# A change to a kernel

A Trainium2 kernel in raw Bass for eight cores. Each change is traced through the code before it is run; then its result is given, and at the end why.

## The inputs

From the reference program:

~~~python
kernel_name = 'mk_macaron_d1_jaxref_2048_098491'
def setup_inputs(seed: int = 0):
    np.random.seed(seed)
    _w = jnp.asarray
    def _L0_attn_setup():
        import jax, jax.numpy as jnp
        import numpy as np
        EMBED_DIM = 2048
        NUM_HEADS = 32
        HEAD_DIM = EMBED_DIM // NUM_HEADS
        BATCH = 2
        SEQ_LEN = 2048
        key = jax.random.key(seed)
        ks = jax.random.split(key, 5)
        scale = 1.0 / np.sqrt(EMBED_DIM)
        x = jax.random.normal(ks[0], (BATCH, SEQ_LEN, EMBED_DIM), dtype=jnp.float32)
        Wq = jax.random.normal(ks[1], (EMBED_DIM, EMBED_DIM), dtype=jnp.float32) * scale
        Wk = jax.random.normal(ks[2], (EMBED_DIM, EMBED_DIM), dtype=jnp.float32) * scale
        Wv = jax.random.normal(ks[3], (EMBED_DIM, EMBED_DIM), dtype=jnp.float32) * scale
        Wo = jax.random.normal(ks[4], (EMBED_DIM, EMBED_DIM), dtype=jnp.float32) * scale
        return {'x': x, 'Wq': Wq, 'Wk': Wk, 'Wv': Wv, 'Wo': Wo}
    _L0_attn_in = _L0_attn_setup()
    def _L0_ffn_setup():
        import jax, jax.numpy as jnp
        import numpy as np
        EPS = 1e-05
        NUM_BITS = 8
        def _round_ste(x):
            return x + jax.lax.stop_gradient(jnp.round(x) - x)
        def _clamp_ste(x, lo=-1.0, hi=1.0):
            return x + jax.lax.stop_gradient(jnp.clip(x, lo, hi) - x)
        def ternary_quantize(w):
            scale = jnp.maximum(jnp.mean(jnp.abs(w)), EPS)
            q = _clamp_ste(_round_ste(w / scale))
            return scale * q
        def quantized_relu2(x, num_bits=NUM_BITS, eps=EPS):
            x = jnp.square(jax.nn.relu(x))
            xmax = jnp.maximum(jnp.max(x, axis=-1, keepdims=True), eps)
            num_steps = 2 ** num_bits - 1
            return _round_ste(x / xmax * num_steps) / num_steps * xmax
        key = jax.random.key(seed)
        k1, k2, k3 = jax.random.split(key, 3)
        B, S, D = (4, 2048, 2048)
        H = 4 * D
        std = 0.5 * D ** (-0.5)
        x = jax.random.normal(k1, (B, S, D), dtype=jnp.float32)
        c_fc = jax.random.normal(k2, (D, H), dtype=jnp.float32) * std
        c_proj = jax.random.normal(k3, (D, H), dtype=jnp.float32) * std
        return {'x': x, 'c_fc': c_fc, 'c_proj': c_proj}
    _L0_ffn_in = _L0_ffn_setup()
    _d = {
        "L0_attn_x": _L0_attn_in["x"],
        "L0_attn_Wq": _L0_attn_in["Wq"],
        "L0_attn_Wk": _L0_attn_in["Wk"],
        "L0_attn_Wv": _L0_attn_in["Wv"],
        "L0_attn_Wo": _L0_attn_in["Wo"],
        "L0_ffn_c_fc": _L0_ffn_in["c_fc"],
        "L0_ffn_c_proj": _L0_ffn_in["c_proj"],
    }
    _x0 = _d["L0_attn_x"]
    _d["L0_attn_x"] = jax.random.normal(jax.random.fold_in(jax.random.key(seed), 1), (8, 2048, 2048), dtype=_x0.dtype)
    del _x0
    return _d
~~~

## The kernel

This version passes the check below. Parts that the changes do not touch are left out, as marked.

~~~python
import numpy as np
import concourse.bass as bass
import concourse.mybir as mybir
from concourse.bass_utils import run_bass_kernel_spmd
from concourse.alu_op_type import AluOpType as OP
F32 = mybir.dt.float32
BF16 = mybir.dt.bfloat16
FP16 = mybir.dt.float16
FP8 = mybir.dt.float8e4
AF = mybir.ActivationFunctionType
AX = mybir.AxisListType
S = 2048
D = 2048
H = 8192
LN_EPS = 1e-5
T_EPS = 1e-5
NELEM_W = float(D * H)
MAGIC = 12582912.0
RND = 8388608.0
KB = 1024
NBANK = 6
TQ = 3
def piece_val(k):
    if k < 64:
        return 16 * (k // 4 + 1)
    if k < 68:
        return 16 * 16
    return 16 * (k // 4 - 1)
class Ffn:
    def __init__(self, nc, tag, before=None):
        self.tag = tag
        self.first = tag == "A"
        def sem(name):
            return nc.alloc_semaphore(f"{tag}_{name}")
        self.v0 = 0 if self.first else 128
        self.u0 = 0 if self.first else 16
        self.h0 = 0 if self.first else 2
        if self.first:
            self.yT = [sem(f"yT{i}") for i in range(4)]
            self.ul = [sem(f"ul{i}") for i in range(2)]
            self.w1ld = [sem(f"w1ld{i}") for i in range(3)]
            self.xm_t = sem("xm_t")
            self.xm_rq = sem("xm_rq")
            self.xm_sq = sem("xm_sq")
            self.xm_d = sem("xm_d")
            self.xm_b = sem("xm_b")
            self.xm_ev = sem("xm_ev")
            self.z1 = sem("z1")
            self.z2 = sem("z2")
            self.z3 = sem("z3")
# ... lines 51 to 57 stand in the diff
            self.mm2 = sem("mm2")
            self.ev2 = sem("ev2")
        else:
            self.yT, self.ul, self.w1ld = before.yT, before.ul, before.w1ld
            self.xm_t, self.xm_rq, self.xm_sq = before.xm_t, before.xm_rq, before.xm_sq
            self.xm_d, self.xm_b, self.xm_ev = before.xm_d, before.xm_b, before.xm_ev
            self.z1, self.z2, self.z3 = before.z1, before.z2, before.z3
        if self.first:
            self.wuld = [sem(f"wuld{i}") for i in range(6)]
            self.rx = [sem(f"rx{i}") for i in range(2)]
            self.vl = [sem(f"vl{i}") for i in range(3)]
        else:
            self.wuld, self.rx = before.wuld, before.rx
            self.vl = before.vl + [sem(f"vl{i}") for i in range(3, 7)]
        self.tT = sem("tT")
        self.wpe = sem("wpe")
        self.wsb = sem("wsb")
        self.wad = sem("wad")
        self.wrl = sem("wrl")
        self.wmx = sem("wmx")
        self.wust = [sem(f"wust{i}") for i in range(4)]
        self.sS = sem("sS")
        self.swd = sem("swd")
        self.swp = sem("swp")
        if not self.first:
            self.swst = [sem(f"swst{i}") for i in range(3)]
        self.vpe = sem("vpe")
        self.vsb = sem("vsb")
        self.vev = sem("vev")
        self.rst = [sem(f"rst{i}") for i in range(2)]
    def pairs1(self):
        return 16 if self.first else 32
    def blocks(self):
        return (2, 3) if self.first else (0, 1, 2, 3)
    def item0(self):
        return 64 if self.first else 0
    def bank1(self, role, n, xy):
        return 2 * ((role + (3 if self.first else 0) - n) % 4) + xy
    def bank2(self, role, m, xy):
        return 2 * ((role - m) % 4) + xy
    def w1slot(self, i):
        return (1, 0, 2)[i % 3] if self.first else i % 3
# ... lines 100 to 102 left out
        before = 0 if self.first else (160, 192, 160)[self.w1slot(i)]
        return before + sum(32 if self.w1raw(k) else 16
                            for k in range(i + 1) if self.w1slot(k) == self.w1slot(i))
    def wulot(self, wi):
        return wi if wi < 2 else 2 + (wi - 2) % 4
    def wucount(self, wi):
        before = 0 if self.first else (16, 16, 224, 224, 208, 208)[self.wulot(wi)]
        return before + (16 if wi < 2 else 16 * ((wi - 2) // 4 + 1))
    def vlcount(self, w):
        k = len(self.vl)
        before = 0 if self.first or w % k > 2 else (608, 592, 592)[w % k]
        return before + 16 * (w // k + 1)
RA, RB, RC, RD = 0, 1, 2, 3
# ... lines 116 to 146 left out
def build_program():
    nc = bass.Bass("TRN2", target_bir_lowering=False)
    x_h = nc.dram_tensor("x", [S, D], F32, kind="ExternalInput").ap()
    cfc_h = nc.dram_tensor("cfc", [16, 128, 8192], F32, kind="ExternalInput").ap()
    cpj_h = nc.dram_tensor("cpj", [16, 128, 8192], F32, kind="ExternalInput").ap()
# ... lines 152 to 155 left out
    w2d = nc.dram_tensor("w2d", [28, 128, 8192], FP8).ap()
    u_d = nc.dram_tensor("u_d", [64, 128, 1024], FP16).ap()
    uw_d = nc.dram_tensor("uw_d", [4, 32, 128, 1024], FP16).ap()
    x1d = nc.dram_tensor("x1d", [S, D], F32).ap()
# ... lines 160 to 174 left out
    O_ACC = 76 * KB
    O_W = 140 * KB
# ... lines 177 to 190 left out
    acc = at("acc", [128, 8 * 2048], F32, O_ACC)
# ... lines 192 to 208 left out
    tq = [at(f"tq{i}", [128, 4096], FP8, O_W + (20 + 4 * i) * KB) for i in range(TQ)]
# ... lines 210 to 243 left out
    A = Ffn(nc, "A")
    Cc = Ffn(nc, "C", A)
    sem = nc.alloc_semaphore
# ... lines 247 to 254 left out
    s_tq = sem("tq")
    s_t3 = sem("t3")
    s_q2st = [sem(f"q2st{i}") for i in range(3)]
    s_tst = [sem(f"tst{i}") for i in range(TQ)]
# ... lines 259 to 409 left out
    def pe_mm2_slab(te, kp, dp):
        i2 = kp * 4 + dp
        te.wait_ge(s_sign2, 8 * (i2 + 1))
        for tc in range(8):
# ... lines 414 to 420 left out
            else:
                te.wait_ge(A.ev2, n2 - NBANK + 1)
            for jl in range(16):
                if dp == 0 and tc == 0:
# ... lines 425 to 430 left out
    def pe_w2_pair(te, F, m, mid):
# ... lines 432 to 444 left out
        for k, (op, role, fresh) in enumerate(SLOTS):
            wi = m * 7 + k
            for xy in range(2):
                if xy == 0:
                    te.wait_ge(F.wuld[F.wulot(wi)], F.wucount(wi))
                if k == 0 and xy == 0:
# ... lines 451 to 456 left out
                    elif m == 1:
                        te.wait_ge(A.ev2, 128)
                if k == 1:
# ... lines 460 to 463 left out
                    else:
                        te.wait_ge(A.ev2, 126)
# ... lines 466 to 471 left out
                if k == 3:
# ... lines 473 to 476 left out
                    else:
                        te.wait_ge(A.ev2, 126)
# ... lines 479 to 489 left out
                for c in range(16):
                    ins = te.matmul(bank(b), held(op, c, xy),
                                    wu[F.wulot(wi)][:, c * 512:(c + 1) * 512],
# ... lines 493 to 497 left out
    def pe_mean(te, wi, b):
        te.wait_ge(s_part, wi + 1)
        te.matmul(ps[:, b * 512:b * 512 + 1], onesf[:], col(V_PART + wi),
                  start=True, stop=True).then_inc(s_tot, 1)
    def pe_ffn(te, F):
        first = F.first
# ... lines 504 to 540 left out
        if first:
            for kp in range(4):
                for dp in range(4):
                    pe_mm2_slab(te, kp, dp)
                    if kp == 0 and dp == 0:
                        pe_xmax_transpose(te, F, 1, 0)
                    if kp == 0 and dp == 2:
# ... lines 548 to 666 left out
    def act_mean(se, k, wi, p):
        se.wait_ge(s_wld[k % 4], piece_val(k))
        if wi == 1 and p == 0:
# ... lines 670 to 675 left out
        se.activation(out=out[:], in_=piece(k)[:], func=AF.Abs, bias=0.0, scale=1.0,
                      accum_out=pmat[:, p:p + 1]).then_inc(s_wfree, 1)
# ... lines 678 to 693 left out
        se.activation(out=wp2[k % 3][:], in_=wp2[k % 3][:], func=AF.Identity,
                      bias=col(V_PMAGIC), scale=col(V_INV + 1)).then_inc(s_r, 1)
    def act_sign2(se, k):
        i2 = k // 8
        se.wait_ge(s_r, 64 + k + 1)
        if k % 8 == 0:
# ... lines 700 to 703 left out
            if i2 >= 3:
                se.wait_ge(A.mm2, 8 * (i2 - 2))
                se.wait_ge(s_tq, 3 * ((i2 - 3) // 2 + 1))
# ... lines 707 to 710 left out
        se.activation(out=qs2[i2 % 3][:, (k % 8) * 1024:(k % 8 + 1) * 1024], in_=wp2[k % 3][:],
                      func=AF.Sign, bias=col(V_NMAGIC), scale=1.0,
                      saturate=False).then_inc(s_sign2, 1)
# ... lines 714 to 720 left out
        se.activation(out=us[w % 3][:, (n % 2) * 512:(n % 2 + 1) * 512], in_=bank(n % NBANK),
                      func=AF.Relu, bias=0.0, scale=1.0).then_inc(A.relu, 1)
# ... lines 723 to 732 left out
        se.activation(out=sb1[q][:], in_=bank(F.bank1(role, n, xy)), func=AF.Copy, bias=0.0,
                      scale=1.0).then_inc(F.wsb, 1)
    def act_w1_relu(se, F, n, q):
# ... lines 736 to 745 left out
        if k < 3:
            se.wait_ge(F.wad, 6 * n + q + 1)
            src = sb1[(0, 1, 2, 3, 4, 5)[q]][:]
        else:
            se.wait_ge(F.wpe, 14 * n + 13 + xy)
            src = bank(F.bank1(RA, n, xy))
        se.activation(out=us[jl][:, half * 512:(half + 1) * 512], in_=src, func=AF.Relu,
                      bias=0.0, scale=1.0).then_inc(F.wrl, 1)
    def act_w2_copy(se, F, m, q):
# ... lines 755 to 757 left out
        if m >= 1:
            se.wait_ge(F.vev, 14 * (m - 1) + q + 1)
        elif q == 0:
            if F.first:
                se.wait_ge(s_q2st[1], q2count(13))
                se.wait_ge(s_tq, 21)
                se.wait_ge(s_t3, 7)
                for i in (0, 1, 3):
                    se.wait_ge(F.wust[i], 16 * 16)
            else:
                for i in range(4):
                    se.wait_ge(F.wust[i], 16 * 32)
        role = (RA, RC, RA)[k]
        se.activation(out=sb2[q][:], in_=bank(F.bank2(role, m, xy)), func=AF.Copy, bias=0.0,
                      scale=1.0).then_inc(F.vsb, 1)
    def act_square(se, F, v):
        se.wait_ge(F.z1, F.v0 + v + 1)
        se.activation(out=zz[v % 2][:], in_=zz[v % 2][:], func=AF.Square, bias=0.0,
                      scale=1.0).then_inc(F.z2, 1)
    def act_xmax_sqrt(se, F, h):
        se.wait_ge(F.xm_rq, F.h0 + h + 1)
        se.activation(out=col(V_SQ + h * 8, 8), in_=col(V_RQ + h * 8, 8), func=AF.Sqrt,
                      bias=0.0, scale=1.0).then_inc(F.xm_sq, 1)
    def act_xmax_spread(se, F, h):
        se.wait_ge(F.xm_b, F.h0 + h + 1)
        lo = spread_bank(F, h)
        se.activation(out=mb[h][:], in_=ps[:, lo * 512:lo * 512 + 1024], func=AF.Copy, bias=0.0,
                      scale=1.0).then_inc(F.xm_ev, 1)
    def act_ln1(se, h, half):
        j = h * 2 + half
        se.wait_ge(s_lv, 8 + j + 1)
        se.activation(out=col(V_STD + half * 4, 4), in_=col(V_VAR + half * 4, 4), func=AF.Sqrt,
                      bias=0.0, scale=1.0).then_inc(s_ls, 1)
    def act_norm1(se, half):
        se.wait_ge(s_lc, half + 3)
        se.wait_ge(A.vpe, 4 if half == 0 else 14 * 7 + 10)
        for q in range(2):
            t = 8 + half * 4 + q
            se.activation(out=ynat(t), in_=acw[:, q * 2048:(q + 1) * 2048], func=AF.Identity,
                          bias=col(V_NB + LATE + half * 4 + q),
                          scale=col(V_RS + LATE + half * 4 + q)).then_inc(s_yn, 1)
    def act_xr(se, t):
# ... lines 800 to 807 stand in the diff
    def act_norm1_early(se, t):
        if t == 0:
            se.wait_ge(s_lc, 2)
            se.wait_ge(A.vpe, 14 * 6)
        se.wait_ge(s_xr[t % 2], 16 * (t // 2 + 1))
        se.activation(out=ynat(t), in_=xr[t % 2][:], func=AF.Identity, bias=col(V_NB + t),
                      scale=col(V_RS + t)).then_inc(s_yn, 1)
    def act_w1_pair(se, F, n, fill):
        for q in range(6):
            act_w1_copy(se, F, n, q)
            if q % 2:
                fill(q // 2)
        for q in range(8):
            act_w1_relu(se, F, n, q)
            if q % 2:
                fill(3 + q // 2)
    def act_w2_pair(se, F, m, squares):
        for q in range(6):
            act_w2_copy(se, F, m, q)
            if q % 2:
                squares(q // 2)
        for q in range(3, 7):
            squares(q)
    def act_ffn(se, F):
        first = F.first
        if first:
            for t in range(64):
                act_mean(se, t, 0, t)
                if t in (11, 21, 31, 41):
                    j = (t - 11) // 10
                    se.wait_ge(s_lv, j + 1)
                    se.activation(out=col(V_STD, 2), in_=col(V_VAR, 2), func=AF.Sqrt,
                                  bias=0.0, scale=1.0).then_inc(s_ls, 1)
            for u in ORD:
                act_sign(se, 64 + u, u)
            for s in range(16):
                for t in range(8):
                    if t % 2 == 0 and s < 15:
                        u = (s + 1) * 4 + ORD[t // 2]
                        act_sign(se, 64 + u, u)
                    if s in LN_SLABS and t == 7:
                        j = 4 + LN_SLABS.index(s)
                        se.wait_ge(s_lv, j + 1)
                        se.activation(out=col(V_STD, 2), in_=col(V_VAR, 2), func=AF.Sqrt,
                                      bias=0.0, scale=1.0).then_inc(s_ls, 1)
                    act_relu(se, s * 8 + t)
        else:
            for n in range(16):
                act_w1_pair(se, F, n, lambda p: None)
        v = 0
        p = 0
        k2 = 0
        for s in range(16):
            n = s if first else 16 + s
            if s == 2:
                act_xmax_sqrt(se, F, 0)
            def fill(q, s=s):
                nonlocal v, p, k2
                if s == 4 and q == 4:
                    act_xmax_spread(se, F, 0)
                if 6 <= s < 14 and q == 2:
                    act_square(se, F, v)
                    act_square(se, F, v + 1)
                    v += 2
                if first and q in (0, 3, 4, 5, 6) and p < 64:
                    act_mean(se, 128 + p, 1, p)
                    p += 1
                if first and s >= 14 and q in (0, 3, 4, 5, 6):
                    act_round2(se, k2)
                    act_sign2(se, k2)
                    k2 += 1
            act_w1_pair(se, F, n, fill)
        if first:
            steps = z_steps()
            for i2 in range(16):
                if i2 == 1:
                    act_xmax_sqrt(se, F, 1)
                if i2 == 3:
                    act_xmax_spread(se, F, 1)
                for t in range(8):
# ... lines 888 to 893 stand in the diff
                        k2 += 1
                    if i2 == 15 and t == 6:
                        act_ln1(se, 0, 0)
            act_ln1(se, 0, 1)
        pairs = 4 * len(F.blocks())
        late = 0
        early = 0
        for m in range(pairs):
            if not first and m == 2:
                act_xmax_sqrt(se, F, 1)
            todo = w2_items(len(F.blocks()), m)
            def squares(q):
                nonlocal v, late, early
                for _ in range(late):
                    act_square(se, F, v)
                    v += 1
# ... lines 910 to 915 stand in the diff
                if first and m >= 6 and q >= 3:
                    act_norm1_early(se, early)
                    if early < 6:
                        act_xr(se, early + 2)
                    early += 1
            act_w2_pair(se, F, m, squares)
            if first and m % 4 == 3:
                act_ln1(se, 1, m // 4)
                act_norm1(se, m // 4)
            if first and m == 3:
# ... lines 926 to 932 stand in the diff
            r = n * 4 + p
            se.wait_ge(s_wst[r % 2], 16 * (r // 2 + 1))
            se.activation(out=wb[n % 2][:, p * 2048:(p + 1) * 2048], in_=wst[r % 2][:],
                          func=AF.Copy, bias=0.0, scale=1.0).then_inc(s_cva, 1)
    def act_gram(se):
        for q in range(2):
            se.wait_ge(A.rst[q], 128)
        for n, (kind, cg, i, c0, w, eng) in enumerate(GT):
            if kind == "main" and i == 0 and cg in (1, 2):
                act_conv(se, cg - 1, (A.vpe, 14 * 8))
            if eng == "A":
                se.wait_ge(g_pe, n + 1)
                se.activation(out=G16[:, i * 2048 + c0:i * 2048 + c0 + w], in_=bank(n % 8, w),
                              func=AF.Copy, bias=0.0,
                              scale=(1.0 / 128 if kind == "main" else 1.0)).then_inc(g_evA, 1)
    def act_attn(se):
        act_gram(se)
        act_conv(se, 2, (p_ev, 16))
        act_conv(se, 3, (p_ev, 32))
        act_conv(se, 4, (p_ev, 48))
        act_conv(se, 5, (p_ev, 64))
        for ec in range(16):
            se.wait_ge(sc_mx, ec + 1)
            se.activation(out=wsm[:, ec * 2048:(ec + 1) * 2048],
                          in_=ps[:, (ec % 2) * 2048:(ec % 2 + 1) * 2048], func=AF.Exp,
                          bias=col(V_NM + ec), scale=16.0,
                          accum_out=col(V_SUM + ec)).then_inc(sc_exp, 1)
            if ec == 4:
                act_conv(se, 6, (sc_pe, 4))
            if ec == 8:
                act_conv(se, 7, (sc_pe, 8))
        for n in range(64):
            se.wait_ge(m_pe, n + 1)
            fc = n % 16
            se.activation(out=Mm[fc // 8][:, (fc % 8) * 2048 + (n // 16) * 512:
                                          (fc % 8) * 2048 + (n // 16 + 1) * 512],
                          in_=bank(n % 8), func=AF.Copy, bias=0.0, scale=1.0).then_inc(m_ev, 1)
        for n in range(64):
            se.wait_ge(n_pe, n + 1)
            se.activation(out=Nm[:, n * 512:(n + 1) * 512], in_=bank(n % 8), func=AF.Copy,
                          bias=0.0, scale=1.0).then_inc(n_ev, 1)
# ... lines 974 to 990 left out
        ve.reciprocal(out=rs, in_=std)
        ve.drain()
        ve.tensor_mul(out=tt, in0=rs, in1=rs)
        ve.drain()
        ve.tensor_mul(out=tt, in0=tt, in1=var)
        ve.drain()
        ve.tensor_scalar(out=tt, in0=tt, scalar1=-0.5, scalar2=1.5, op0=OP.mult, op1=OP.add)
        ve.drain()
        ve.tensor_mul(out=rs, in0=rs, in1=tt)
        ve.drain()
        mean = vec[:, V_MV + 2 * c:V_MV + 2 * (c + n)].rearrange("p (n k) -> p n k", k=2)[:, :, 0]
        return ve.scalar_tensor_tensor(out=col(V_NB + o, n), in0=mean, scalar=-1.0, in1=rs,
                                       op0=OP.mult, op1=OP.mult)
    def dve_aggr(ve, c, b):
        ve.bn_aggr(out=vec[:, V_MV + 2 * c:V_MV + 2 * c + 2], in_=bst[:, b * 24:(b + 1) * 24])
    def dve_var(ve, c, n):
        var = vec[:, V_MV + 2 * c:V_MV + 2 * (c + n)].rearrange("p (n k) -> p n k", k=2)[:, :, 1]
        return ve.tensor_scalar(out=col(V_VAR + c, n), in0=var, scalar1=LN_EPS, scalar2=None,
                                op0=OP.add)
# ... lines 1010 to 1030 left out
    def dve_mean(ve, wi):
        ve.wait_ge(s_wfree, 64 if wi == 0 else 192)
        ve.tensor_reduce(out=col(V_PART + wi), in_=pmat[:], axis=AX.X, op=OP.add).then_inc(s_part, 1)
    def dve_scale(ve, wi):
        ve.wait_ge(s_tot, wi + 1)
        sb = col(V_SB + wi)
        ve.tensor_scalar(out=sb, in0=mean_at(wi), scalar1=1.0 / NELEM_W,
                         scalar2=T_EPS, op0=OP.mult, op1=OP.max)
        ve.drain()
        ve.reciprocal(out=col(V_INV + wi), in_=sb)
        ve.drain()
        if wi == 0:
# ... lines 1043 to 1060 left out
        ve.tensor_scalar(out=piece(k)[:], in0=piece(k)[:], scalar1=col(V_INV + u // 64),
                         scalar2=MAGIC, op0=OP.mult, op1=OP.add).then_inc(s_r, 1)
# ... lines 1063 to 1071 left out
    def mean_at(wi):
        b = 6 if wi == 0 else A.bank1(RD, 13, 0)
# ... lines 1074 to 1089 left out
        ve.tensor_tensor(out=sb1[own][:], in0=bank(F.bank1(role, n, xy)), in1=sb1[own][:],
                         op=OP.add).then_inc(F.wad, 1)
    def dve_w1_max(ve, F, n, q):
# ... lines 1093 to 1096 left out
        if k < 3:
            ve.wait_ge(F.wad, 6 * n + q + 1)
            src = sb1[q][:]
        else:
            ve.wait_ge(F.wrl, 8 * n + q + 1)
            src = bank(F.bank1(RA, n, xy))
        if n % 16 == 0 and q in (0, 2):
            i = ve.tensor_scalar(out=m, in0=src, scalar1=0.0, scalar2=None, op0=OP.max)
        else:
            ve.wait_ge(F.wmx, 8 * n + q)
            i = ve.tensor_tensor(out=m, in0=src, in1=m, op=OP.max)
# ... lines 1108 to 1126 left out
        ve.tensor_tensor(out=out, in0=x, in1=y, op=OP.subtract).then_inc(F.tT, 1)
# ... lines 1128 to 1141 left out
        ve.tensor_tensor(out=s1, in0=a21, in1=a22, op=OP.add, saturate=False).then_inc(F.swd, 1)
        ve.wait_ge(F.swd, 2 * i + 1)
        ve.tensor_tensor(out=s2, in0=s1, in1=a11, op=OP.subtract,
                         saturate=False).then_inc(F.swd, 1)
        ve.tensor_tensor(out=s3, in0=a11, in1=a21, op=OP.subtract,
                         saturate=False).then_inc(F.swp, 1)
        ve.wait_ge(F.swd, 2 * i + 2)
        ve.wait_ge(F.swp, 2 * i + 1)
        ve.tensor_tensor(out=a21, in0=a12, in1=s2, op=OP.subtract,
                         saturate=False).then_inc(F.swp, 1)
    def dve_tq(ve, pr, q):
        s0, s1 = qs2[(2 * pr) % 3], qs2[(2 * pr + 1) % 3]
        b11, b21 = s0[:, 0:4096], s0[:, 4096:8192]
        b12, b22 = s1[:, 0:4096], s1[:, 4096:8192]
        if q == 0:
            ve.wait_ge(s_sign2, 8 * (2 * pr + 1) + 4)
            x, y = b12, b11
            if pr:
                ve.wait_ge(s_tst[0], 32 * pr)
        if q == 1:
            ve.wait_ge(s_sign2, 8 * (2 * pr + 2))
            ve.wait_ge(s_tq, 3 * pr + 1)
            x, y = b22, tq[0][:]
        if q == 2:
            ve.wait_ge(s_tq, 3 * pr + 2)
            x, y = b21, tq[1][:]
        if pr == 0:
            ve.wait_ge(s_wfree, 192)
        elif q:
            ve.wait_ge(s_tst[q], 16 * pr)
        ve.tensor_tensor(out=tq[q][:], in0=x, in1=y, op=OP.subtract, saturate=False).then_inc(s_tq, 1)
# ... lines 1173 to 1176 left out
        ve.tensor_reduce(out=mx, in_=ps[:, lo * 512:lo * 512 + 1024].rearrange("p (t k) -> p t k", k=128),
                         axis=AX.X, op=OP.max)
        ve.drain()
        ve.tensor_mul(out=m2, in0=mx, in1=mx)
        ve.drain()
        ve.tensor_scalar(out=m2, in0=m2, scalar1=col(V_EPSQ), scalar2=None, op0=OP.max)
        ve.drain()
        ve.reciprocal(out=rq, in_=m2)
        ve.drain()
        ve.tensor_scalar(out=rq, in0=rq, scalar1=255.0, scalar2=None,
                         op0=OP.mult).then_inc(F.xm_rq, 1)
# ... lines 1188 to 1190 left out
        ve.reciprocal(out=tt, in_=sq)
        ve.drain()
        ve.tensor_mul(out=tt, in0=tt, in1=rq)
        ve.drain()
        ve.tensor_add(out=tt, in0=tt, in1=sq)
        ve.drain()
        ve.tensor_scalar(out=tt, in0=tt, scalar1=0.5, scalar2=None, op0=OP.mult)
# ... lines 1198 to 1203 left out
        ve.tensor_scalar(out=col(V_SC + h * 8, 8), in0=col(V_M2 + h * 8, 8), scalar1=col(V_C),
                         scalar2=None, op0=OP.mult)
# ... lines 1206 to 1224 left out
        ve.tensor_tensor(out=zz[v % 2][:].rearrange("p (k c) -> p k c", c=512),
                         in0=ld[:].rearrange("p (k c) -> p k c", c=512), in1=m,
                         op=OP.mult).then_inc(F.z1, 1)
# ... lines 1228 to 1245 left out
        ve.tensor_scalar(out=aP[g % 2][:, jl * 1024:(jl + 1) * 1024], in0=zz[v % 2][:],
                         scalar1=RND, scalar2=RND, op0=OP.add,
                         op1=OP.subtract).then_inc(F.z3, 1)
    def dve_s(ve, F, rr, q):
# ... lines 1250 to 1255 left out
        if q == 0:
            ve.wait_ge(F.z3, F.v0 + F.item0() + 16 * (rr + 1))
            if rr == 0 and F.first:
                ve.wait_ge(A.mm2, 120)
                ve.wait_ge(s_tq, 24)
# ... lines 1261 to 1271 left out
        if q == 2:
            if rr == 0 and F.first:
                ve.wait_ge(s_sign2, 128)
                ve.wait_ge(s_tst[0], 256)
# ... lines 1276 to 1279 left out
        ve.tensor_tensor(out=out, in0=x, in1=y, op=op).then_inc(F.sS, 1)
    def dve_ev2(ve, kp, dp, tc):
        n2 = (kp * 4 + dp) * 8 + tc
        ve.wait_ge(A.mm2, n2 + 1)
        a = acc[:, tc * 2048 + dp * 512:tc * 2048 + (dp + 1) * 512]
        if n2 == 0:
            ve.wait_ge(A.wrl, 8 * 16)
        if kp == 0:
            ve.tensor_scalar(out=a, in0=bank(PLAIN2[n2 % NBANK]), scalar1=col(V_SC + tc),
                             scalar2=None, op0=OP.mult).then_inc(A.ev2, 1)
            return
        ve.wait_ge(A.ev2, n2 - 31)
        if kp == 2:
            ve.wait_ge(A.xadd, n2 - 63)
        ve.scalar_tensor_tensor(out=a, in0=bank(PLAIN2[n2 % NBANK]), scalar=col(V_SC + tc),
                                in1=a, op0=OP.mult, op1=OP.add).then_inc(A.ev2, 1)
        if kp == 3:
            ve.wait_ge(A.ev2, n2 + 1)
            ve.bn_stats(out=bst[:, tc * 24 + dp * 6:tc * 24 + dp * 6 + 6], in_=a)
    def dve_xadd(ve, b):
        dp, tc = b // 8, b % 8
        a = acc[:, tc * 2048 + dp * 512:tc * 2048 + (dp + 1) * 512]
        ve.wait_ge(A.xl[b % 2], 16 * (b // 2 + 1))
        ve.wait_ge(A.ev2, 33 + b)
        ve.tensor_tensor(out=a, in0=a, in1=xq[b % 2][:], op=OP.add).then_inc(A.xadd, 1)
    def dve_w2_ev(ve, F, m, e):
        xy = e % 2
        rr, np_ = m // 2, m % 2
        tbi, kg = rr // 2, rr % 2
        k = (0, 1, 2, 0, 1, 2, 3)[e // 2]
        tile = xy + (0, 2, 0, 2)[k]
        n = 2 * np_ + (0, 1, 1, 0)[k]
        a = acw[:, tile * 2048 + n * 512:tile * 2048 + (n + 1) * 512]
        sc = col(V_SC + F.blocks()[tbi] * 4 + tile)
        if e < 6:
            ve.wait_ge(F.vsb, 6 * m + e + 1)
            if kg == 0 and e == 0:
                ve.wait_ge(F.rx[np_], 16 * (F.h0 + tbi + 1))
            if kg == 1:
                ve.wait_ge(F.vev, 14 * (m - 2) + 8 + e + 1)
            src = sb2[e][:]
        else:
            ve.wait_ge(F.vpe, 14 * m + e + 1)
            if e < 12:
                ve.wait_ge(F.vev, 14 * m + e - 6 + 1)
            elif kg == 1:
                ve.wait_ge(F.vev, 14 * (m - 2) + e + 1)
            src = bank(F.bank2((RB, RA, RC, RA)[e // 2 - 3], m, xy))
        ve.scalar_tensor_tensor(out=a, in0=src, scalar=sc, in1=a, op0=OP.mult,
                                op1=OP.add).then_inc(F.vev, 1)
        if F.first and kg == 1 and e >= 6:
            ve.wait_ge(F.vev, 14 * m + e + 1)
            ve.bn_stats(out=bst[:, tile * 24 + n * 6:tile * 24 + n * 6 + 6], in_=a)
# ... lines 1333 to 1349 left out
    def dve_ffn(ve, F):
        first = F.first
# ... lines 1352 to 1421 left out
        if first:
            steps = z_steps()
            for i2 in range(16):
                kp, dp = i2 // 4, i2 % 4
                if i2 == 1:
                    dve_xmax(ve, F, 1)
                if i2 == 2:
                    dve_xmax_root(ve, F, 1)
                    dve_out_scale(ve, 1)
                for tc in range(8):
                    step = i2 * 8 + tc
                    if held and held[0][1] <= step - 2:
                        dve_round_a(ve, F, held.pop(0)[0])
                    if step in steps:
                        if len(held) == 2:
                            dve_round_a(ve, F, held.pop(0)[0])
                        dve_z(ve, F, v)
                        held.append((v, step))
                        v += 1
                    if i2 % 2 == 0 and tc == 6:
                        dve_tq(ve, i2 // 2, 0)
                    if i2 % 2 and tc in ((1, 4) if i2 < 15 else (0, 1)):
                        dve_tq(ve, i2 // 2, 1 if tc < 2 and (tc == 0 or i2 < 15) else 2)
                    if i2 == 15 and tc == 4:
                        dve_s(ve, F, 0, 0)
                    dve_ev2(ve, kp, dp, tc)
                    if 32 <= step < 96 and step % 2 == 0:
                        dve_xadd(ve, (step - 32) // 2)
                    if i2 == 15:
                        if tc == 3:
                            dve_ln1_stats(ve, 0, 0)
                        if tc == 7:
                            dve_ln1_stats(ve, 1, 4)
                            dve_s(ve, F, 0, 1)
                            dve_s(ve, F, 0, 2)
                            dve_s(ve, F, 0, 3)
                            dve_ln1_chain(ve, 0, 0)
                            dve_ln1_chain(ve, 0, 1)
        blocks = len(F.blocks())
        held = 0
        for m in range(4 * blocks):
            rr = m // 2
            if not first and m == 3:
                dve_xmax_root(ve, F, 1)
                dve_out_scale(ve, 1)
            todo = w2_items(blocks, m)
# ... lines 1468 to 1475 stand in the diff
                for _ in range(held):
                    dve_z(ve, F, v)
                    v += 1
                if m % 2 and rr + 1 < 2 * blocks:
                    if i == 4:
                        dve_s(ve, F, rr + 1, 0)
                        dve_s(ve, F, rr + 1, 1)
                    if i == 6:
                        dve_s(ve, F, rr + 1, 2)
                        dve_s(ve, F, rr + 1, 3)
            if first and m % 4 == 3:
                dve_ln1_stats(ve, m // 4, 0)
                dve_ln1_chain(ve, 1, m // 4)
                dve_norm1(ve, m // 4)
    def dve_gram(ve):
        ve.wait_ge(s_yn, 12)
        for q in range(2):
            ve.wait_ge(A.rst[q], 128)
        for n, (kind, cg, i, c0, w, eng) in enumerate(GT):
            if eng != "D":
                continue
            ve.wait_ge(g_pe, n + 1)
            o = i * 2048 + c0
            if kind == "main":
                ve.scalar_tensor_tensor(out=G16[:, o:o + 128], in0=bank(n % 8, 128), scalar=1.0 / 128,
                                        in1=identf[:], op0=OP.mult, op1=OP.mult,
                                        accum_out=col(V_DG + i))
                ve.drain()
                ins = ve.scalar_tensor_tensor(out=G16[:, o:o + 128], in0=bank(n % 8, 128),
                                              scalar=1.0 / 128, in1=offm[:], op0=OP.mult, op1=OP.mult)
                if w > 128:
                    ins = ve.tensor_scalar(out=G16[:, o + 128:o + w],
                                           in0=ps[:, (n % 8) * 512 + 128:(n % 8) * 512 + w],
                                           scalar1=1.0 / 128, scalar2=None, op0=OP.mult)
                    ve.drain()
            else:
                ins = ve.tensor_copy(out=G16[:, o:o + w], in_=bank(n % 8, w))
            ins.then_inc(g_evD, 1)
    def dve_attn(ve):
        dve_gram(ve)
        for n in range(64):
# ... lines 1517 to 1590 left out
            dve_rstd(ve, 0, 1, t % 2).then_inc(s_lc, 1)
            if t == 13:
                dve_w1_s(ve, Cc, 0)
        dve_w1_t(ve, Cc, 0, 2)
        dve_w1_t(ve, Cc, 0, 3)
    def vector_program(ve):
        ve.memset(onesf[:], 1.0)
        ve.memset(col(V_NMAGIC), -MAGIC)
        ve.memset(col(V_PMAGIC), MAGIC)
        ve.wait_ge(s_const, 16)
        ve.tensor_copy(out=identh[:], in_=identf[:])
        ve.tensor_scalar(out=offm[:], in0=identf[:], scalar1=-1.0, scalar2=1.0, op0=OP.mult,
                         op1=OP.add)
        ve.drain()
        ve.nop().then_inc(s_cst2, 1)
        dve_ffn(ve, A)
        dve_attn(ve)
        dve_ffn(ve, Cc)
    def pool_u(gp, w):
        gp.wait_ge(A.relu, 2 * (w + 1))
        gp.dma_start(out=u_d[w], in_=us[w % 3][:]).then_inc(A.ust[w % 3], 16)
    def pool_uw(gp, F, n, jl):
        h = 1 if F.first else n // 16
        jc = (n % 16) * 4 + jl
        gp.wait_ge(F.wrl, 8 * n + 5 + jl)
        dst = uw_d[2 * h:2 * h + 2, jc // 2, :, (jc % 2) * 512:(jc % 2 + 1) * 512]
        gp.dma_start(out=dst.rearrange("b p c -> p b c"),
                     in_=us[jl][:].rearrange("p (b c) -> p b c", c=512)).then_inc(F.wust[jl], 16)
    def pool_q2(gp, i2):
        kp, np_, odd = i2 // 4, (i2 % 4) // 2, i2 % 2
        gp.wait_ge(s_sign2, 8 * (i2 + 1))
        to = w2d[(kp // 2 * 2 + np_) * 7:(kp // 2 * 2 + np_) * 7 + 7]
        c = (kp % 2) * 4096
        q = qs2[i2 % 3]
        if not odd:
            gp.dma_start(out=to[0][:, c:c + 4096], in_=q[:, 0:4096]).then_inc(s_q2st[i2 % 3], 16)
            gp.dma_start(out=to[3][:, c:c + 4096], in_=q[:, 4096:8192]).then_inc(s_q2st[i2 % 3], 16)
        else:
            gp.dma_start(out=to[5][:, c:c + 4096], in_=q[:, 4096:8192]).then_inc(s_q2st[i2 % 3], 16)
            pr = i2 // 2
            gp.wait_ge(s_tq, 3 * pr + 1)
# ... lines 1632 to 1642 stand in the diff
        slab = w1[F.w1slot(i)]
        if not F.first:
# ... lines 1645 to 1650 stand in the diff
    def pool_ffn(gp, F, dst):
        n = 0
        if F.first:
            for s in range(16):
                gp.wait_ge(s_sign, 4 * (s + 1))
                gp.dma_start(out=w1d[s][:, 0:8192], in_=qs[s % 2][:]).then_inc(s_qst[s % 2], 16)
                if s == 15:
                    pool_w1_s(gp, F, 0)
                for jl in range(4):
                    pool_u(gp, s * 4 + jl)
        for n in range(F.pairs1()):
            if n < 15:
                pool_w1_s(gp, F, n + 1)
            for jl in range(4):
                pool_uw(gp, F, n, jl)
# ... lines 1666 to 1675 stand in the diff
            tb = F.blocks()[m // 4]
            np_ = m % 2
            if F.first and m >= 6:
                for t in range(4 * (m - 6), 4 * (m - 5)):
                    pool_y(gp, t)
            for tile in range(4):
                gp.wait_ge(F.vev, 14 * m + 11 + tile)
                t = tb * 4 + tile
                gp.dma_start(out=dst[t * 128:(t + 1) * 128, np_ * 1024:(np_ + 1) * 1024],
                             in_=acw[:, tile * 2048 + np_ * 1024:tile * 2048 + (np_ + 1) * 1024]
                             ).then_inc(F.rst[np_], 16)
            if F.first and np_:
                for tile in range(4):
                    pool_y(gp, tb * 4 + tile)
    def pool_program(gp):
        pool_ffn(gp, A, x1d)
        for t in range(16):
            if t == 15:
                pool_w1_s(gp, Cc, 0)
            gp.wait_ge(o_ev, 4 * (t + 1))
            gp.dma_start(out=x2d[t * 128:(t + 1) * 128, :],
                         in_=xt[t % 3][:]).then_inc(s_x2[t % 3], 16)
        pool_ffn(gp, Cc, out_h)
    def piece_src(k):
        src = cfc_h if k < 128 else cpj_h
        k %= 128
        sl = 15 - k // 4 if k < 64 else (k - 64) // 4
        return src[sl, :, (k % 4) * 2048:(k % 4 + 1) * 2048]
    def sp_piece(sy, k):
        if 72 <= k < 132:
            back = 8 if k < 76 else 4
            sy.wait_ge(s_wfree, 4 * ((k - back) // 4) + ORD.index(k % 4) + 1)
        elif k >= 4:
            sy.wait_ge(s_wfree, k - 3)
        sy.dma_start(out=piece(k)[:], in_=piece_src(k)).then_inc(s_wld[k % 4], 16)
    def sp_x0(sy, t):
        if t >= 4:
            sy.wait_ge(s_ynorm, t - 3)
        sy.dma_start(out=xs[t % 4][:], in_=x_h[t * 128:(t + 1) * 128, :]).then_inc(s_xs[t % 4], 16)
    def sp_turn(sy, F, src, t):
        dst = yTA[t // 8][:].rearrange("p (k c) -> p k c", c=1024)[:, :, (t % 8) * 128:(t % 8 + 1) * 128]
        sy.dma_start(out=dst, in_=src[:], transpose=True).then_inc(F.yT[t % 4], 16)
# ... lines 1718 to 1727 left out
        sy.dma_start(out=wp2[k % 3][:],
                     in_=cpj_h[k // 8, :, (k % 8) * 1024:(k % 8 + 1) * 1024]
                     ).then_inc(s_wld[k % 3], 16)
# ... lines 1731 to 1758 left out
        sy.dma_start(out=w1[slot][:],
                     in_=w1d[i - 16][:, 2048:16384]).then_inc(F.w1ld[slot], 16)
    def sp_u(sy, F, v):
        k = 2 if v < NUL else len(F.vl)
        w = v - NUL
        if v < NUL:
            if v >= 2:
                sy.wait_ge(F.z1, F.v0 + v - 1)
        elif w >= k:
            sy.wait_ge(F.z1, F.v0 + v - k + 1)
        elif w < 2:
            sy.wait_ge(F.z1, F.v0 + NUL - 1 + w)
        elif w == 2:
            sy.wait_ge(F.wust[2], 16 * F.pairs1())
        else:
            sy.wait_ge(F.vpe, 2)
        if v < F.item0():
            sy.wait_ge(F.ust[v % 3], 16 * (v // 3 + 1))
            src = u_d[v]
        else:
            j = v - F.item0()
            tb, kg, q = F.blocks()[j // 32], (j // 16) % 2, 2 * (j % 16)
            jc = (2 * kg + (q % 16) // 8) * 16 + (8 if q >= 16 else 0) + q % 8
            n = jc // 4 + (16 if tb >= 2 and not F.first else 0)
            for i in (jc % 4, jc % 4 + 1):
                sy.wait_ge(F.wust[i], 16 * (n + 1))
            src = uw_d[tb, jc // 2]
        if v < NUL:
            sy.dma_start(out=ul[v % 2][:], in_=src).then_inc(F.ul[v % 2], 16)
        else:
            sy.dma_start(out=vl[w % k][:], in_=src).then_inc(F.vl[w % k], 16)
    def sp_wu(sy, F, wi):
        slot = F.wulot(wi)
        if wi == 0:
            if F.first:
                sy.wait_ge(s_sign2, 128)
                for i in (5, 6, 7):
                    sy.wait_ge(s_q2st[i % 3], q2count(i))
                for i in range(3):
                    sy.wait_ge(s_tst[i], (128, 64, 64)[i])
            else:
                sy.wait_ge(F.wpe, 14)
        elif wi == 1:
            if F.first:
                for i in (1, 2):
# ... lines 1804 to 1810 stand in the diff
        else:
            sy.wait_ge(F.vpe, 2 * (wi - 3))
        if wi == 14 and F.first:
            for i in (13, 14, 15):
                sy.wait_ge(s_q2st[i % 3], q2count(i))
            for i in range(3):
                sy.wait_ge(s_tst[i], (256, 128, 128)[i])
        m, op = wi // 7, wi % 7
        kg, np_ = (m // 2) % 2, m % 2
        sy.dma_start(out=wu[slot][:], in_=w2d[(kg * 2 + np_) * 7 + op]).then_inc(F.wuld[slot], 16)
# ... lines 1821 to 1827 stand in the diff
                sy.wait_ge(F.wmx, 8 * 32)
                sy.wait_ge(F.wrl, 8 * 32)
        else:
            sy.wait_ge(F.rst[np_], 64 * tbi)
        tb = F.blocks()[tbi]
# ... lines 1833 to 1839 stand in the diff
            sy.wait_ge(A.xadd, b - 1)
        dp, tc = b // 8, b % 8
        sy.dma_start(out=xq[b % 2][:],
                     in_=x_h[tc * 128:(tc + 1) * 128, dp * 512:(dp + 1) * 512]
                     ).then_inc(A.xl[b % 2], 16)
    def sp_ffn(sy, F, src):
        first = F.first
        if first:
            for k in range(64):
                sp_piece(sy, k)
                if k >= 4 and (k - 4) % 5 == 0 and (k - 4) // 5 < 8:
                    sp_x0(sy, (k - 4) // 5)
                if k >= 14 and (k - 14) % 5 == 0 and (k - 14) // 5 < 8:
                    sp_turn0(sy, (k - 14) // 5)
            for t in range(4, 64):
                if t >= 8:
                    sp_piece(sy, 64 + t // 4 * 4 + ORD[t % 4])
                s = t // 4
                if t % 4 == 2 and s + 1 in LN_SLABS:
                    j = LN_SLABS.index(s + 1)
                    sp_x0(sy, 8 + 2 * j)
                    sp_x0(sy, 9 + 2 * j)
                if t % 4 == 2 and s - 3 in LN_SLABS:
                    j = LN_SLABS.index(s - 3)
                    sp_turn0(sy, 8 + 2 * j)
                    sp_turn0(sy, 9 + 2 * j)
            sp_w1(sy, F, 0)
            for k in range(128, 132):
                sp_piece(sy, 128 + ORD[k - 128])
            sp_w1(sy, F, 2)
            sp_w1(sy, F, 1)
            k = 132
            for s in range(16):
                for t in range(5):
                    if t == 3 and 5 <= s < 13:
                        sp_u(sy, F, 2 * (s - 5))
                        sp_u(sy, F, 2 * (s - 5) + 1)
                    if k < 192:
                        sp_piece(sy, k)
                        k += 1
                if s < 13:
                    sp_w1(sy, F, s + 3)
            for k2 in range(11):
                sp_piece2(sy, k2)
            k2 = 11
            v = NUL
            steps = z_steps()
            for _ in range(3):
                sp_u(sy, F, v)
# ... lines 1889 to 1897 stand in the diff
                    if k2 < 128:
                        sp_piece2(sy, k2)
                        k2 += 1
        else:
            for n in range(32):
                if 5 <= n - 16 < 13:
                    sp_u(sy, F, 2 * (n - 21))
                    sp_u(sy, F, 2 * (n - 21) + 1)
                if n + 3 < 32:
                    sp_w1(sy, F, n + 3)
            v = NUL
        blocks = len(F.blocks())
        todo = [c for m in range(4 * blocks) for c in w2_items(blocks, m)] + [0] * 8
        for wi in range(2):
            sp_wu(sy, F, wi)
        for _ in range(3):
            sp_u(sy, F, v)
            v += 1
        sp_wu(sy, F, 2)
        sp_wu(sy, F, 3)
        load_rx(sy, F, src, 0, 0)
        sp_wu(sy, F, 4)
        sp_wu(sy, F, 5)
        load_rx(sy, F, src, 0, 1)
        sp_u(sy, F, v)
        v += 1
        ahead = 3
        for w in range(28 * blocks):
            if w + 6 < 28 * blocks:
                sp_wu(sy, F, w + 6)
            for _ in range(todo[w + ahead]):
                sp_u(sy, F, v)
                v += 1
            if not first and w >= 21 and w % 28 == 21 and w + 28 < 28 * blocks:
                load_rx(sy, F, src, w // 28 + 1, 0)
            if not first and w >= 28 and w % 28 == 0:
                load_rx(sy, F, src, w // 28, 1)
    def sp_wst(sy, r):
        n = r // 4
        if r < 2:
            sy.wait_ge(A.vev, 14 * 8)
# ... lines 1939 to 1944 left out
        sy.dma_start(out=wst[r % 2][:],
                     in_=watt_h[n, :, (r % 4) * 2048:(r % 4 + 1) * 2048]).then_inc(s_wst[r % 2], 16)
    def sp_yTt(sy, t):
# ... lines 1948 to 1952 left out
        dst = yTt[t % 4][:].rearrange("p (k c) -> p k c", c=128)
        sy.dma_start(out=dst, in_=yd[t * 128:(t + 1) * 128, :],
                     transpose=True).then_inc(s_yTt[t % 4], 16)
    def sp_xt(sy, t):
# ... lines 1957 to 1961 left out
        sy.dma_start(out=xt[t % 3][:], in_=x1d[t * 128:(t + 1) * 128, :]).then_inc(s_xt[t % 3], 16)
# ... lines 1963 to 1983 left out
    def sync_program(sy):
        sy.dma_start(out=identf[:], in_=id_h).then_inc(s_const, 16)
        sp_ffn(sy, A, x_h)
# ... lines 1987 to 2019 left out
~~~

## The check

Each version is built for the chip and then run in the instruction-level simulator with its race detector on. The run must end, and the outputs must be finite and agree with the reference within bounds. A version can fail by a data race, a semaphore race, a deadlock, NaN or inf, wrong values, a read of memory that it has not written, or a refusal by the build. The simulator fills memory that was never written with NaN and refuses most reads of bytes that still belong to an earlier tile.

## Change 1, to the kernel above

~~~diff
--- before.py
+++ after.py
@@ -51,7 +51,7 @@
             self.ust = [sem(f"ust{i}") for i in range(3)]
             self.xl = [sem(f"xl{i}") for i in range(2)]
             self.xadd = sem("xadd")
-            self.xst = [sem(f"xst{i}") for i in range(5)]
+            self.xst = [sem(f"xst{i}") for i in range(2)]
             self.mm1 = sem("mm1")
             self.relu = sem("relu")
             self.mx = sem("mx")
@@ -800,8 +800,8 @@
         if t < 2:
             se.wait_ge(A.z1, 128)
             se.wait_ge(A.z3, 128)
-            for i in range(5):
-                se.wait_ge(A.xst[i], 16 if i < 4 else 64)
+            for i in range(2):
+                se.wait_ge(A.xst[i], 64)
         else:
             se.wait_ge(s_yn, yn_count(t - 2))
         se.dma_start(out=xr[t % 2][:], in_=x1d[t * 128:(t + 1) * 128, :]).then_inc(s_xr[t % 2], 16)
@@ -888,6 +888,9 @@
                     if i2 * 8 + t - 1 in steps:
                         act_square(se, F, v)
                         v += 1
+                    b = (i2 * 8 + t - 30) // 2
+                    if t % 2 == 0 and 0 <= b < 32:
+                        load_xq(se, b)
                     if k2 < 128:
                         act_round2(se, k2)
                         act_sign2(se, k2)
@@ -910,6 +913,8 @@
                 late = todo[q]
                 if not first and m == 3 and q == 5:
                     act_xmax_spread(se, F, 1)
+                if first and m == 4 and q == 2:
+                    load_rx(se, A, x_h, 1, 1)
                 if first and m == 6 and q == 0:
                     act_xr(se, 0)
                     act_xr(se, 1)
@@ -926,7 +931,6 @@
                 se.wait_ge(s_yn, 2)
                 se.wait_ge(s_yv, 2)
                 load_rx(se, A, x_h, 1, 0)
-                load_rx(se, A, x_h, 1, 1)
     def act_conv(se, n, wait):
         se.wait_ge(*wait)
         for p in range(4):
@@ -1468,8 +1472,10 @@
             for i in range(7):
                 if not first and m == 1 and i == 5:
                     dve_xmax(ve, F, 1)
-                dve_w2_ev(ve, F, m, 2 * i)
-                dve_w2_ev(ve, F, m, 2 * i + 1)
+                late = first and m == 0
+                for k in ((0, 1, 2) if late and i == 2 else () if late and i < 2 else (i,)):
+                    dve_w2_ev(ve, F, m, 2 * k)
+                    dve_w2_ev(ve, F, m, 2 * k + 1)
                 for q in range(held):
                     dve_round_a(ve, F, v - held + q)
                 held = todo[i]
@@ -1632,11 +1638,15 @@
             gp.dma_start(out=to[1][:, c:c + 4096], in_=tq[0][:]).then_inc(s_tst[0], 16)
             gp.wait_ge(s_tq, 3 * pr + 2)
             gp.dma_start(out=to[2][:, c:c + 4096], in_=tq[1][:]).then_inc(s_tst[1], 16)
+            if pr == 7:
+                gp.wait_ge(s_tq, 24)
+                gp.dma_start(out=to[6][:, c:c + 4096], in_=tq[2][:]).then_inc(s_tst[2], 16)
             gp.wait_ge(s_tst[0], 32 * pr + 16)
             gp.tensor_tensor(out=tq[0][:], in0=q[:, 4096:8192], in1=q[:, 0:4096], op=OP.subtract,
                              saturate=False).then_inc(s_t3, 1)
-            gp.wait_ge(s_tq, 3 * pr + 3)
-            gp.dma_start(out=to[6][:, c:c + 4096], in_=tq[2][:]).then_inc(s_tst[2], 16)
+            if pr < 7:
+                gp.wait_ge(s_tq, 3 * pr + 3)
+                gp.dma_start(out=to[6][:, c:c + 4096], in_=tq[2][:]).then_inc(s_tst[2], 16)
             gp.wait_ge(s_t3, pr + 1)
             gp.dma_start(out=to[4][:, c:c + 4096], in_=tq[0][:]).then_inc(s_tst[0], 16)
     def pool_w1_s(gp, F, i):
@@ -1645,6 +1655,11 @@
             gp.wait_ge(F.swp, 2 * i + 2)
             gp.dma_start(out=w1d[i][:, 8192:16384],
                          in_=slab[:, 6144:14336]).then_inc(F.swst[i % 3], 16)
+    def pool_x1(gp, dp, g):
+        gp.wait_ge(A.ev2, 96 + 8 * dp + 4 * g + 4)
+        rows = x1d[g * 512:(g + 1) * 512, dp * 512:(dp + 1) * 512]
+        src = acc[:].rearrange("p (t c) -> p t c", c=2048)[:, 4 * g:4 * g + 4, dp * 512:(dp + 1) * 512]
+        gp.dma_start(out=rows.rearrange("(t p) c -> p t c", p=128), in_=src).then_inc(A.xst[g], 16)
     def pool_y(gp, t):
         gp.wait_ge(s_yv if t in (10, 11, 14, 15) else s_yn, yn_count(t))
         gp.dma_start(out=yd[t * 128:(t + 1) * 128, :], in_=ynat(t)).then_inc(s_yd[t % 2], 16)
@@ -1666,10 +1681,9 @@
         if F.first:
             for i2 in range(16):
                 pool_q2(gp, i2)
-            for tc in range(8):
-                gp.wait_ge(F.ev2, 120 + tc + 1)
-                gp.dma_start(out=dst[tc * 128:(tc + 1) * 128, :],
-                             in_=acc[:, tc * 2048:(tc + 1) * 2048]).then_inc(F.xst[min(tc, 4)], 16)
+                if i2 >= 12:
+                    for g in range(2):
+                        pool_x1(gp, i2 - 12, g)
         for m in range(4 * len(F.blocks())):
             if (m // 2) % 2 == 0:
                 continue
@@ -1804,7 +1818,7 @@
                     sy.wait_ge(s_tst[i], 128)
         elif wi < 6:
             if F.first:
-                sy.wait_ge(F.xst[wi - 2], 16)
+                sy.wait_ge(F.xst[0], 64)
                 sy.wait_ge(s_lv, 9)
             else:
                 sy.wait_ge(F.wpe, 14 * 32)
@@ -1821,7 +1835,7 @@
     def load_rx(sy, F, src, tbi, np_):
         if tbi == 0:
             if F.first:
-                sy.wait_ge(F.xst[4], 64)
+                sy.wait_ge(F.xst[1], 64)
                 sy.wait_ge(s_lv, 10)
             else:
                 sy.wait_ge(F.wpe, 14 * 32)
@@ -1833,7 +1847,7 @@
         dst = acw[:].rearrange("p (t c) -> p t c", c=2048)[:, :, np_ * 1024:(np_ + 1) * 1024]
         rows = src[tb * 512:(tb + 1) * 512, np_ * 1024:(np_ + 1) * 1024]
         sy.dma_start(out=dst, in_=rows.rearrange("(t p) c -> p t c", p=128)).then_inc(F.rx[np_], 16)
-    def sp_xq(sy, b):
+    def load_xq(sy, b):
         if b < 2:
             sy.wait_ge(A.wust[b], 16 * 16)
         else:
@@ -1889,9 +1903,6 @@
                 v += 1
             for i2 in range(16):
                 for t in range(8):
-                    b = (i2 * 8 + t - 30) // 2
-                    if t % 2 == 0 and 0 <= b < 32:
-                        sp_xq(sy, b)
                     while v - NUL < len(steps) and steps[v - NUL] <= i2 * 8 + t + 3:
                         sp_u(sy, F, v)
                         v += 1
~~~

### Trace

1. The hunks in the diff's order.
- `xst` shrinks from 5 semaphores to 2.
- `act_xr` waits both `xst` at 64.
- `act_ffn` issues `load_xq(se, b)` in the slab loop: `xq`, `xl`, `xadd`.
- `load_rx(se, A, x_h, 1, 1)` moves from after m=3 to m=4, q=2: `acw`, `rx[1]`.
- `dve_ffn`, m=0 of A: evictions e=0..5 all move to i=2.
- `pool_q2`, pr=7: the `tq[2]` store goes before the Pool subtract.
- `pool_x1` is new: `acc` to `x1d`, eight stores of [128,4,512], issued after `pool_q2(12..15)`. The eight full-row stores go.
- `sp_wu` for wi=2..5 waits `xst[0]` 64; `load_rx` tbi=0 waits `xst[1]` 64.
- `sp_xq` becomes `load_xq` and leaves the SP loop.

2. `xst` counts. `pool_x1(dp, g)` runs for dp=0..3, so each `xst[g]` gets 4×16=64. Every printed wait asks for 64, the full total. The Trainium skill's DMA page warns that an intermediate value of a shared semaphore does not tell which bytes landed; none is waited on. Indices 2..4 are gone, and the printed uses are all converted.

3. Does `pool_x1` read finished data? It waits `ev2 >= 96+8*dp+4*g+4`. In kp=3, `n2 = (12+dp)*8+tc`; the last of the group is tc=4g+3, so its count is 96+8dp+4g+4, exact. First: dp=0,g=0 waits 100 (n2=96..99). Middle: dp=2,g=0 waits 116. Last: dp=3,g=1 waits 128. `xadd` was folded in earlier: b=31 runs at step 94, and n2=95 waits `xadd` 32. After n2 the columns are only read, by `bn_stats`. The next `ev2` writes other dp columns or other tiles. Source [128,4,512] and rows rearranged to p,t,c agree, and partitions lie in dim 0.

4. Are overwrites of `acc` still ordered? The old waits matched tiles 0..3 to wi 2..5 and tiles 4..7 to `acw`. Now `xst[0]`=64 means all four column blocks of tiles 0..3 are stored, and `xst[1]`=64 those of 4..7. The `s_lv` 9 and 10 waits for the statistics remain. The new waits are at least as strong per tile. `act_xr` reads `x1d` rows of tiles 0..7 after both.

5. Can Pool deadlock, now that it waits for `ev2` between `pool_q2` calls?
- After `pool_q2(12)` it needs ev2 104. DVE up to step 103 includes `dve_tq(6,0)` at step 102: `s_tst[0]` 192, from pr 0..5, given by q2(11); sign2 108. Signs of i2=13 reuse `qs2[1]`, last used by 10 and already stored.
- After q2(13), ev2 112: `dve_tq(6,1)` and `(6,2)` wait `s_tst[1]`, `s_tst[2]` 96, from pr 0..5. Done.
- After q2(14), ev2 120: `dve_tq(7,0)` at step 118 needs sign2 124 and `s_tst[0]` 224, from q2(13). Signs of 15 reuse slot 0, stored by q2(12), and need `s_tq` 21, from DVE step 108.
- After q2(15), ev2 128: `dve_s(…,0)` at tc=4 prints z3, mm2 120 and `s_tq` 24. The `s_tst[0]` 256 wait is in q=2, after ev2 of tc=7, and its store precedes `pool_x1(3,·)`.
No cycle on the printed lines.

6. `pool_q2` for pr=7. `s_tq` 24 comes from `dve_tq(7,2)` at step 121, which needs `s_tst[2]` 112 (pr 0..6) and `s_tq` 23. None needs the Pool subtract. The subtract writes `tq[0]`, last read by `dve_tq(7,1)` (`s_tq` 23, already waited) and by the to[1] store (`s_tst[0]` 240). Store totals 256,128,128 are unchanged.

7. `load_xq` on the Activation queue: legal, since `act_xr` already issues DMAs there. Order: b<2 waits `wust[b]` 256, and all `pool_uw` precede `pool_q2(0)`. For b>=2, `xadd >= b-1` says that add b-2, the reader of the same buffer, is done. `xl[b%2]` thus has one load in flight, and the reader waits 16*(b//2+1).

8. Does ACT blocking there starve DVE? ACT at step N=30+2b waits for DVE step n=28+2b=N-2. Before the i2 loop, k2=10 (s=14 and 15, five each), so before step N ACT has issued 10+N=n+12 signs.
- The slab of step n needs 8*(n//8+1) <= n+8.
- `dve_tq(…,0)` at n=8*i2+6 needs 8*i2+12=n+6.
- Example b=2: ACT step 34, DVE step 32, signs issued 44, needed 40. Last, b=31: step 92, DVE 90, signs 102, needed 96.
Squares: DVE at step n rounds items z'd by step n-2, squared at ACT step n-1, before the load at N. The z pushed when two are held has no older round pending than that.

9. Could SP feed run dry? SP step n loads piece 11+n and sends `sp_u` up to step n+3. The lines of `sp_piece2` before its DMA are left out; a three-slot reuse implies that sign n+9 is needed, given at ACT step n-2. ACT step N needs the piece of SP step N-1, so ACT step N-3. DVE's z at N-2 needs SP step N-5. All earlier, so closed.

10. Did SP lose an ordering with `sp_xq`? It lost `wust[0]`, `wust[1]` and `xadd` up to 30. `sp_wu(0)` waits `s_sign2` 128, and those signs follow ACT's `load_xq` waits in ACT's queue, so both facts return. In between SP writes `vl` and `wp2`; `vl` slots have z1 or `wust[2]` waits, and `uw_d` reads have their own `wust` waits. The addresses of `xq` and `wp2` are left out.

11. `load_rx(1,1)` at m=4. It waits `rst[1]` 64, the four stores of m=3, which Pool issues without needing ACT's m=4. ACT's `s_yn` and `s_yv` waits still precede it, after m=3. It writes columns 1024..2047 of `acw`; DVE's m=4 has np_=0, n=0 or 1, columns 0..1023. The first user, m=5 e=0, waits `rx[1]` 32. Ordered.

12. DVE at m=0. i=0: z of todo[0]. i=1: rounds those, needing ACT `squares(1)`, which follows copies q=0..3. Those need `vpe`, and at m=0 no `vev`. i=2: e=0..5, then rounds needing `squares(2)` after copies 4, 5. Would PE need `vev` 1..4 before those copies? Evictions e<6 read `sb2`, so ACT's copy, not DVE's, frees the bank; PE's own m=0 waits are partly left out. `e=6` waits vev 1, already given. The rounds write the second `aP` buffer, whose kp=3 users ended before DVE's last `ev2` (mm2 128). Loads for the early z's are issued by SP before `sp_wu(6)`'s vpe wait.

13. Names: `late` in `dve_ffn` is a plain local; `load_xq` and `pool_x1` are defined before any program calls them; no printed `sp_xq` call remains.

14. Weighing: no fault stands. The riskiest new access is ACT's `load_xq`, closed by `sy.wait_ge(A.xadd, b - 1)` and a sign lead of n+12 against n+8. Next is `pool_x1`, closed by its exact `ev2` wait. What remains open is left-out waits in PE's m=0 and unseen addresses. The forecast is a pass.

Verdict before the run: it passes the check (chance of passing: 85 in 100).

### Result

The version passed the check. It also gave the right result on a Trainium2 chip.

## Why change 1 passed

A near version failed with a data race:

~~~text
RaceCondition: Single-core race (core 0)
READ(acw_119) without proper synchronization with prior op WRITE(acw_119) that updates A_rx0 to 16, but this READ only waited on A_rx0 >= 0. The prior op is SDMA packets on HWDGE queue of SP (qSPDynamicHW) engines 0,1,2,3,4,5,6,7,8,9,10,11,12,13,14,15 (#464 on engine 0).
Prior Instruction I-37889 :  SP DMACopy out=[dt.float32@acw_119_set:[[8192, 128], [2048, 4], [1, 1024]]] in=[dt.float32@x_set+2097152:[[2048, 128], [262144, 4], [1, 1024]]] queue=qSPDynamicHW mode=Copy oob_is_err=True cce_op=AluOpType.bypass single_packet=False ant_dge_precooked=True  update:S[A_rx0]+=16
[cut]
~~~

From that version to this one:

~~~diff
--- before.py
+++ after.py
@@ -1474,5 +1474,5 @@
                     dve_xmax(ve, F, 1)
                 late = first and m == 0
-                for k in ((2, 0, 1) if late and i == 2 else () if late and i < 2 else (i,)):
+                for k in ((0, 1, 2) if late and i == 2 else () if late and i < 2 else (i,)):
                     dve_w2_ev(ve, F, m, 2 * k)
                     dve_w2_ev(ve, F, m, 2 * k + 1)
~~~

The place is A's m=0 in `dve_ffn`, where e=0..5 now all run at i=2. Each eviction adds into `acw`, which `load_rx` has filled from x, but the wait for that load stands on one eviction only: `if kg == 0 and e == 0:` then `ve.wait_ge(F.rx[np_], 16 * (F.h0 + tbi + 1))`, here `rx[0]` at 16. With `(0, 1, 2)` e=0 comes first, so its wait also holds back every later eviction on the Vector queue.

With `(2, 0, 1)` e=4 comes first: tile 0, n=1, `acw` columns 512..1023, with no `rx` wait. The message shows this: a READ of `acw_119` that "only waited on A_rx0 >= 0" against the SP copy that raises A_rx0 to 16. The copy's x offset 2097152 is row 1024, block 2, so it is the first `load_rx` with np_=0. The printed part of the message does not name the reading instruction; e=4, the first in the queue, is likely.

The rule, from the code and the message, is that a load's one wait must precede the first access to its bytes. The order matters elsewhere too: in `dve_w2_ev` eviction q+6 (q=0..5), which adds into the same `acw` columns as eviction q, reads `vev` count q+1 as eviction q done, which `(2, 0, 1)` would break. No shown run reports that.

The trace in hindsight. The decider is the order of the m=0 evictions. Step 12 follows that hunk through `vpe`, `vev` and the squares but never tests the `rx[0]` wait on e=0, so the riskiest dependence went unstated; step 14 ranks `load_xq` first instead. The recounts hold: ev2 104 and 128, `s_tq` 24 at step 121, signs n+12 against n+8. Step 9 rests on left-out lines of `sp_piece2`. Step 12 rests on left-out PE waits and on a guess that the rounds write "the second `aP` buffer". Step 10 leaves the addresses of `xq` and `wp2` open. The pass shows that the simulator met no fault in those places; the correct chip result is separate.

To carry over. When evictions on one engine are moved or reordered, find which single one carries the wait for a shared load and check that it still comes before every other access to those bytes; check too that counts read elsewhere as "eviction q done" keep that meaning.
